# A change to a kernel

A Trainium2 kernel in raw Bass. Each change is traced through the code before it is run; then its result is given, and at the end why.

## The inputs

The reference program's inputs, by name, type and shape:

~~~text
L0_attn_hidden_states: float32 [2, 512, 256]
L0_attn_in_proj_w: float32 [1024, 256]
L0_attn_conv_w: float32 [512, 4]
L0_attn_conv_b: float32 [512]
L0_attn_x_proj_w: float32 [160, 512]
L0_attn_dt_proj_w: float32 [512, 128]
L0_attn_dt_proj_b: float32 [512]
L0_attn_A_log: float32 [512, 16]
L0_attn_D: float32 [512]
L0_attn_out_proj_w: float32 [256, 512]
L0_ffn_gate_w: float32 [64, 256]
L0_ffn_w13: float32 [64, 256, 256]
L0_ffn_w2: float32 [64, 256, 128]
~~~

## The kernel

This version passes the check below. Parts that the changes do not touch are left out, as marked.

~~~python
from contextlib import ExitStack
import concourse.bass as bass
from concourse import mybir
F32 = mybir.dt.float32
BF16 = mybir.dt.bfloat16
I32 = mybir.dt.int32
U32 = mybir.dt.uint32
ALU = mybir.AluOpType
ACT = mybir.ActivationFunctionType
AX = mybir.AxisListType
P = 128
B, L, DM = 2, 512, 256
DI, NS, DC, R = 512, 16, 4, 128
E, K, INTER = 64, 8, 128
T = B * L
NT = T // P
KD = DM // P
DT = DI // P
G = B * DT
UNITS = G * NS
TILES = T * K // P + E
# ... lines 22 to 27 stand in the diff
CW, CB, DTB, DSKIP, ALOG, NPAR = 0, DC, DC + 1, DC + 2, DC + 3, DC + 3 + NS
assert UNITS == P and TILES == 128 and NT == G and L == 512 and DM == 2 * P and 2 * INTER == DM
def program(nc, x, w_in, par, w_x, w_dt, w_out, w_gate, w_moe, out, bc_dram, slot_x, slot_y):
    with ExitStack() as ctx:
        def sb(name, shape, dt=F32):
            return ctx.enter_context(nc.sbuf_tensor(name, shape, dt))
        def sem(name):
            return ctx.enter_context(nc.semaphore(name))
        x_sb = sb("x_sb", [P, NT, DM])
# ... lines 37 to 42 left out
        bc = sb("bc", [P, NS, 2, L])
        wring = sb("wring", [P, 4, WCOL])
        prob = sb("prob", [P, NT, E])
        mask = sb("mask", [P, NT, E])
        key = sb("key", [P, NT, E])
# ... lines 48 to 64 stand in the diff
        d_col = sb("d_col", [P, G, 1])
        dtb2 = sb("dtb2", [P, DT, 1])
        stats = sb("stats", [P, NT, 6])
        mv = sb("mv", [P, NT, 2])
# ... lines 69 to 75 left out
        k8 = sb("k8", [P, NT, K])
        c8 = sb("c8", [P, NT, K])
# ... lines 78 to 83 left out
        base = sb("base", [E, 1])
        upto = sb("upto", [E, 1])
        tile_e = sb("tile_e", [1, TILES], I32)
        xg = sb("xg", [P, 2, 2, DM])
        th = sb("th", [P, 2 * INTER])
# ... lines 89 to 94 stand in the diff
        bcs = dbu
        dtr = hc
        xpad_f = xpad[:].rearrange("p b d l -> p (b d l)")[:, 0:G * L].rearrange("p (g l) -> p g l", g=G)
        z_sb = xpad_f
        sp_l = dtu
# ... lines 100 to 115 stand in the diff
        rows = [xT[:].rearrange("p k t -> p (k t)").rearrange("p (k d) -> p k d", k=K),
                win[:].rearrange("p k e -> p (k e)").rearrange("p (k d) -> p k d", k=K),
                dt_sb[:, 0:DT].rearrange("p g l -> p (g l)").rearrange("p (k d) -> p k d", k=K),
                dtu[:, 0:DT].rearrange("p g l -> p (g l)").rearrange("p (k d) -> p k d", k=K)]
# ... lines 120 to 123 left out
        def dA_light(n):
            return ROW[n % 2][:] if n % NS else dA[:, 0]
        OUT = [PS[i][:, 0:DM] for i in (4, 5, 6, 7, 1, 2, 4, 5)]
        ld_x, ld_x1, ld_gate, ld_in, ld_par, ld_wx, ld_wdt, ld_wout = map(
            sem, "ld_x ld_x1 ld_gate ld_in ld_par ld_wx ld_wdt ld_wout".split())
        consts, zset = sem("consts"), sem("zset")
        zeroed = sem("zeroed")
        ln, sd_ready = sem("ln"), sem("sd_ready")
        xt_ps, xt_ready = sem("xt_ps"), sem("xt_ready")
        pe_r, rt, ac_r = sem("pe_r"), sem("rt"), sem("ac_r")
        paired = sem("paired")
        in_ps, in_ready, in_tap = sem("in_ps"), sem("in_ready"), sem("in_tap")
        conv = [sem(f"conv{d}") for d in range(DT)]
        u_ready = sem("u_ready")
        bc_ps, bc_row, bc_st = map(sem, "bc_ps bc_row bc_st".split())
        bc_ld = [sem(f"bc_ld{q}") for q in range(NS // 4)]
        split, picked = sem("split"), sem("picked")
        row_ps = [sem("row_ps0"), sem("row_ps1")]
        row_ok = [sem("row_ok0"), sem("row_ok1")]
# ... lines 143 to 149 stand in the diff
        w_ld = [sem(f"w_ld{i}") for i in range(8)]
        y_st = [sem("y_st0"), sem("y_st1")]
        t_ok, xc_ok, gu_ok, th_ok, gt_ok, hh_ok, ye_ok, yc_ok = map(
            sem, "t_ok xc_ok gu_ok th_ok gt_ok hh_ok ye_ok yc_ok".split())
        tick = sem("tick")
        g_ld = [sem(f"g_ld{i}") for i in range(4)]
        z_ps, z_ok, c8_eq, c8_pr, c8_ok = map(sem, "z_ps z_ok c8_eq c8_pr c8_ok".split())
        dg_ok, cb_ok, cb_out, o_ps, fin, o_st = map(sem, "dg_ok cb_ok cb_out o_ps fin o_st".split())
        x_t = x.rearrange("(t p) d -> p t d", p=P)
        out_t = out.rearrange("(t p) d -> p t d", p=P)
# ... lines 160 to 181 stand in the diff
        @block.sync
        def _(sp):
            sp.dma_start(x_sb[:, 0:NT // 2], x_t[:, 0:NT // 2]).then_inc(ld_x, 16)
            sp.dma_start(x_sb[:, NT // 2:NT], x_t[:, NT // 2:NT]).then_inc(ld_x1, 16)
            sp.dma_start(wgate[:], w_gate.rearrange("(k p) e -> p k e", p=P)).then_inc(ld_gate, 16)
            sp.dma_start(win[:], w_in.rearrange("(k p) e -> p k e", p=P)).then_inc(ld_in, 16)
            sp.dma_start(pars[:], par.rearrange("(t p) n -> p t n", p=P)).then_inc(ld_par, 16)
            sp.wait_ge(zset, 1)
            n = TILES * P // ZERO_DMAS
            for i in range(ZERO_DMAS):
                sp.dma_start(slot_x[i * n:(i + 1) * n].rearrange("(p r) d -> p (r d)", p=P), zeros).then_inc(zeroed, 16)
# ... lines 193 to 199 stand in the diff
            sp.wait_ge(zeroed, 16 * ZERO_DMAS)
            sp.wait_ge(rt, RT_CUM)
            for q in range(NS // 4):
                for c in range(2):
                    sp.dma_start(bc[:, 4 * q:4 * q + 4, c], bc_v[c, 4 * q:4 * q + 4].partition_broadcast(P)).then_inc(bc_ld[q], 16)
            sp.wait_ge(rt, RT_TILE)
            for j in range(2):
                sp.sem_inc(y_st[j], 16)
            for j in (6, 7):
                sp.sem_inc(w_ld[j], 16)
            def load_w(p, i):
                for j in range(2):
                    e = sp.value_load(tile_e[0:1, bass.ds(2 * p + j, 1)], min_val=0, max_val=E - 1)
                    sp.dma_start(w_buf[2 * i + j], w_moe[bass.ds(e, 1)].rearrange("a p n -> p (a n)")).then_inc(w_ld[2 * i + j], 16)
            def load_x(p, i):
# ... lines 215 to 227 stand in the diff
                    if not last:
                        sp.wait_ge(t_ok, p + 1)
                        load_x(p + 4, i)
                    if not last or i < 2:
                        sp.wait_ge(ye_ok, p + 1 + C)
# ... lines 233 to 253 stand in the diff
        def _(pool):
            nc.gpsimd.memset(zeros, 0.0).then_inc(zset, 1)
            nc.gpsimd.memset(ones[:], 1.0).then_inc(consts, 1)
            nc.gpsimd.memset(xpad[:, :, :, 0:DC - 1], 0.0).then_inc(consts, 1)
            nc.gpsimd.iota(thr[:], [[P, 8]], base=0, channel_multiplier=0,
# ... lines 259 to 265 stand in the diff
                                    pattern=[[1, E]], channel_multiplier=-1).then_inc(consts, 1)
# ... lines 267 to 277 stand in the diff
                nc.gpsimd.tensor_tensor(dbu[:, j], at(dtu, g), bc[:, bass.ds(n, 1), 0].rearrange(
                    "p a l -> p (a l)"), ALU.mult).then_inc(dbu_ok, 1)
            def add_pair(r, j):
                pool.wait_ge(hc_ok, G1 * NS + 2 * r + 2 + C)
                pool.wait_ge(acc_ok, G1 * NS + 2 * r - 2 + C)
                nc.gpsimd.tensor_tensor(hps[j], hc[:, 0], hc[:, 1], ALU.add).then_inc(hp_ok, 1)
            def pairs(g, q):
                for i in range(2):
                    for j in range(2):
                        spread_u(g, 4 * q + 2 * i + j, j)
                    add_pair((g - G1) * QG + 2 * q + i - 1, 1 - i)
            with pool.Fori(G1, DT) as g:
# ... lines 290 to 299 stand in the diff
            pool.wait_ge(dA_ok, DT * NS)
            pool.wait_ge(dbu_ok, (DT - 1) * NS)
            pool.wait_ge(dbv_ok, NS)
            for t in range(NT):
                if t >= 4:
                    pool.wait_ge(cb_ok, K * (t - 2))
                for k in range(K):
                    pool.indirect_dma_start(
                        rows[t % 4][:, k, :], None, slot_y,
                        bass.IndirectOffsetOnAxis(ap=slot_r[:, t * K + k:t * K + k + 1], axis=0)).then_inc(g_ld[t % 4], 16)
        @block.vector
        def _(dve):
            def conv_block(d):
                dve.wait_ge(in_ready, 2 * d + 2)
                dve.wait_ge(in_tap, 2 * d + 2)
                for j in range(DC - 1):
                    if j:
                        dve.wait_ge(conv[d], j)
                    nc.vector.scalar_tensor_tensor(u[:, :, d], xpad[:, :, d, j:j + L], pars[:, d, CW + j:CW + j + 1],
                                                   u[:, :, d], ALU.mult, ALU.add).then_inc(conv[d], 1)
# ... lines 320 to 385 left out
            for i, first in enumerate((-1.0, float(LAG * P - 1))):
                nc.vector.tensor_scalar(both[i], k8f, first, None, ALU.add).then_inc(paired, 1)
# ... lines 388 to 393 left out
                nc.vector.tensor_scalar(both[i], both[i], 8, 8, ALU.logical_shift_right, ALU.logical_shift_left).then_inc(paired, 1)
            for i in range(2):
                dve.wait_ge(paired, 8 + i)
                nc.vector.tensor_tensor(half[:, i], half[:, i], place[:, i], ALU.bitwise_or).then_inc(paired, 1)
# ... lines 398 to 407 stand in the diff
                                        k8[:, t:t + 2].unsqueeze(3).broadcast_to([P, 2, K, E]), ALU.is_equal).then_inc(c8_eq, 1)
            def pick_prob(t):
                dve.wait_ge(c8_eq, t // 2 + 1)
                nc.vector.tensor_tensor(picks, picks, prob[:, t:t + 2].unsqueeze(2).broadcast_to([P, 2, K, E]),
                                        ALU.mult).then_inc(c8_pr, 1)
            def weigh(t):
                dve.wait_ge(c8_pr, t // 2 + 1)
                nc.vector.tensor_reduce(c8[:, t:t + 2], picks, AX.X, ALU.add).then_inc(c8_ok, 1)
            for t in (0, 2, 4):
                if t:
                    dve.wait_ge(c8_ok, t // 2)
# ... lines 419 to 424 stand in the diff
                nc.vector.tensor_copy(d_col[:, b * DT:(b + 1) * DT], pars[:, :, DSKIP:DSKIP + 1]).then_inc(small, 1)
            nc.vector.tensor_scalar(dtb2[:], pars[:, :, DTB:DTB + 1], 2.0, None, ALU.mult).then_inc(small, 1)
            dve.wait_ge(small, 5)
            dve.wait_ge(picked, 1)
            nc.vector.tensor_tensor(pick[:], pick[:], ident[0:3 * 2 * NS, 2 * 2 * NS:3 * 2 * NS], ALU.add).then_inc(picked, 1)
            dve.wait_ge(split, 1)
            nc.vector.tensor_tensor(rest[0:3 * 2 * NS], PS[3][0:3 * 2 * NS, :], parts[:], ALU.subtract).then_inc(split, 1)
# ... lines 432 to 476 left out
            def spread_u(g, n, j):
                dve.wait_ge(scan_ok, g * NS + n + C - 1)
                nc.vector.tensor_tensor(dbu[:, j], at(dtu, g), bc[:, bass.ds(n, 1), 0].rearrange("p a l -> p (a l)"),
                                        ALU.mult).then_inc(dbv_ok, 1)
            def scan(g, n, j, fall=None):
                s = g * NS + n
                dve.wait_ge(dA_ok, s + 1)
                dve.wait_ge(hc_ok, s + C)
                nc.vector.tensor_tensor_scan(H[:], dA[:, j] if fall is None else fall, dbu[:, j], 0.0, ALU.mult, ALU.add).then_inc(scan_ok, 1)
            def times_c(g, n, j, ring=None):
                s = g * NS + n
                dve.wait_ge(scan_ok, s + C + 1)
                nc.vector.tensor_tensor(ring[n % len(ring)] if ring else hc[:, j], H[:], bc[:, bass.ds(n, 1), 1].rearrange("p a l -> p (a l)"),
                                        ALU.mult).then_inc(hc_ok, 1)
            def finish_group(g):
                dve.wait_ge(acc_ok, (g + 1) * NS + C)
                nc.vector.scalar_tensor_tensor(at(u_g, g), at(u_g, g), at(d_col, g), Y_ACC[:], ALU.mult, ALU.add).then_inc(y_out, 1)
                dve.wait_ge(y_out, g + 2)
                nc.vector.tensor_tensor(at(u_g, g), at(u_g, g), at(z_sb, g), ALU.mult).then_inc(yz_ok, 1)
            def hidden(p, i):
                bank = GU[1 - i]
                dve.wait_ge(th_ok, p + 1)
                nc.vector.scalar_tensor_tensor(gt[:], th[:], 1.0, bank[:, 0:2 * INTER], ALU.add, ALU.mult).then_inc(gt_ok, 1)
                dve.wait_ge(ye_ok, p + C)
# ... lines 501 to 510 stand in the diff
                    if j == 0 or after is None:
# ... lines 512 to 527 stand in the diff
                        n = 4 * c + k
                        dve.wait_ge(dbu_ok, (g - G1) * NS + n + 1)
                        scan(g, n, k % 2, dA_light(n))
                        if k in (0, 3):
                            hidden(p + 3 * c + (0 if k == 0 else 2), (3 * c + (0 if k == 0 else 2)) % 2)
                        if k % 2 == 0:
                            dve.wait_ge(hp_ok, (g - G1) * QG + n // 2 + 1)
                        times_c(g, n, k % 2)
                        if k == 1:
                            hidden(p + 3 * c + 1, (3 * c + 1) % 2)
                            if c == 0:
                                finish_group(g - 1)
            def row_c(m):
                dve.wait_ge(row_ps[1], m + 1)
                dve.wait_ge(hc_ok, (DT - 1) * NS + m + 1 + C)
                nc.vector.tensor_copy(bc[:, bass.ds(m, 1), 1].rearrange("p a l -> p (a l)"), ROW[1][:]).then_inc(row_ok[1], 1)
            def heavy(q, rows):
                for j in range(2):
                    n = 2 * q + j
                    dve.wait_ge(dbu_ok, (GH - G1) * NS + n + 1)
                    scan(GH, n, j)
                    hidden(V_HEAVY + n, j)
                    if j == 0:
                        dve.wait_ge(hp_ok, (GH - G1) * QG + q + 1)
# ... lines 552 to 561 stand in the diff
                heavy(q, True)
# ... lines 563 to 597 stand in the diff
            nc.scalar.activation(sd[:], ve[:], ACT.Sqrt).then_inc(sd_ready, 1)
            for h in range(2):
                act.wait_ge(xt_ps, 2 * h + 2)
                nc.scalar.copy(xT[:, 1, h * 512:(h + 1) * 512], PS[2 * h + 1][:]).then_inc(xt_ready, 1)
# ... lines 602 to 604 left out
            nc.scalar.activation(prob[:], prob[:], ACT.Exp).then_inc(ac_r, 1)
            act.wait_ge(consts, CONSTS)
# ... lines 607 to 623 left out
            def keep_z(g):
                act.wait_ge(z_ps, g + 1)
                nc.scalar.copy(z_sb[:, g], Z_BANK[g][:]).then_inc(z_ok, 1)
            act.wait_ge(small, 5)
            for g in range(G):
                act.wait_ge(dt_ps, g + 1)
                nc.scalar.activation(sp_e[g], PS[4 + g % 4][:], ACT.Abs, bias=dtb2[:, g % DT]).then_inc(dt_abs, 1)
                act.wait_ge(dt_abs, g + 1)
                nc.scalar.activation(sp_e[g], sp_e[g], ACT.Exp, scale=-1.0).then_inc(sp_x, 1)
                if g >= 4:
                    keep_z(g - 4)
# ... lines 635 to 640 stand in the diff
            def decay(g, n, j, fall=None):
                act.wait_ge(scan_ok, g * NS + n + C - 1)
# ... lines 643 to 652 stand in the diff
                nc.scalar.copy(xTs[:, i].rearrange("p b d -> p (b d)"), XT[:]).then_inc(xc_ok, 1)
            def tanh(p, i):
                act.wait_ge(gu_ok, p + C + 1)
                act.wait_ge(hh_ok, p + C)
                nc.scalar.activation(th[:], GU[1 - i][:, 0:2 * INTER], ACT.Tanh, scale=0.5).then_inc(th_ok, 1)
            def take_y(p, i, half):
                act.wait_ge(ye_ok, p + C + 1)
                act.wait_ge(y_st[i], half * 16 + 16)
                nc.scalar.copy(ysb[:, i].rearrange("p b d -> p (b d)"), YT[:]).then_inc(yc_ok, 1)
# ... lines 662 to 666 left out
            def light(g, p, half):
                for m in range(LIGHT):
                    n = m // 3 * 4
                    take_x(p + m, m % 2)
                    if m % 3 == 0:
                        decay(g, n + 1, 1, dA_light(n + 1))
                    tanh(p + m, m % 2)
                    if m % 3 == 0:
                        decay(g, n + 2, 0, dA_light(n + 2))
                    elif m % 3 == 1:
                        decay(g, n + 3, 1, dA_light(n + 3))
                    else:
                        decay(g + (n + 4) // NS, (n + 4) % NS, 0, dA_light(n + 4))
                    take_y(p + m, m % 2, half + m // 2)
            def heavy(q, rows, after=None):
                for j in range(2):
                    n = 2 * q + j
                    take_x(V_HEAVY + n, j)
                    if j == 0:
                        decay(GH, n + 1, 1)
                    else:
                        decay(*(after or (GH, n + 1)), 0)
                    tanh(V_HEAVY + n, j)
# ... lines 690 to 699 stand in the diff
            heavy(QG - 1, True, (GH + 1, 0))
# ... lines 701 to 724 stand in the diff
                    for k in (2 * i, 2 * i + 1):
# ... lines 726 to 732 stand in the diff
        def _(pe):
            pe.wait_ge(consts, CONSTS)
            for h in range(2):
                pe.wait_ge(ln, 2 * NT + 2 + (h + 1) * NT // 2)
                for k in range(KD):
# ... lines 738 to 762 left out
            mm.then_inc(pe_r, 1)
            project_in(4)
            pe.wait_ge(rt, RT_NT)
            nc.tensor.matmul(PS[4][0:E, 0:1], tri[:], n_tile[:], start=True, stop=True).then_inc(pe_r, 1)
            project_in(5)
            pe.wait_ge(rt, RT_POS)
            for t in range(NT):
                mm = nc.tensor.transpose(PS[7][:, t * E:(t + 1) * E], cum[:, t * P:(t + 1) * P], ident[0:E, 0:E])
            mm.then_inc(pe_r, 1)
            pe.wait_ge(rt, RT_CMP)
# ... lines 773 to 778 stand in the diff
                pe.wait_ge(u_ready, k + 1)
                for b in range(B):
                    mm = nc.tensor.matmul(PS[2 + b][0:3 * 2 * NS], wx[:, k, R:], u[:, b, k], start=(k == 0), stop=(k == DT - 1))
                    if k == DT - 1:
                        mm.then_inc(bc_ps, 1)
                for b in range(B):
# ... lines 785 to 792 stand in the diff
                    pe.wait_ge(dt_max, g - 3)
                nc.tensor.matmul(PS[4 + g % 4][:], wdt[:, g % DT * P:(g % DT + 1) * P], dtr[:, g // DT],
                                 start=True, stop=True).then_inc(dt_ps, 1)
            def project_z(g):
# ... lines 797 to 801 left out
                if 4 <= g < 6:
                    pe.wait_ge(z_ok, g - 2)
# ... lines 804 to 819 left out
            pe.wait_ge(dt_max, G)
            for s_ in (gu_ok, acc_ok, ye_ok):
                pe.sem_inc(s_, C)
            pe.sem_inc(cb_ok, K)
            for c in range(2):
                pe.sem_inc(row_ok[c], 1)
            def sum_states(g, n, ring, count):
                pe.wait_ge(hc_ok, g * NS + n + C + 1)
                if n == 0:
                    pe.wait_ge(y_out, g + 1)
# ... lines 830 to 837 stand in the diff
                pe.wait_ge(xg_ld[i], O * 16 + 16)
                pe.wait_ge(xc_ok, p + C)
                for j in range(2):
                    for k in range(KD):
                        mm = nc.tensor.transpose(XT[:, (2 * j + k) * P:(2 * j + k + 1) * P],
                                                 x_buf[i][:, j, k * P:(k + 1) * P], ident[:])
                mm.then_inc(t_ok, 1)
            def gate_up(O, i):
                p = 4 * O + i
                pe.wait_ge(hh_ok, p + C - 1)
# ... lines 848 to 864 left out
            def step(O, i):
                fetch(O, i)
                gate_up(O, i)
                down(O, i)
            def sum_pair(r, j, g=None):
                pe.wait_ge(hp_ok, r + 2)
                if g is not None:
                    pe.wait_ge(y_out, g + 1)
                nc.tensor.matmul(Y_ACC[:], ident[:], hps[j], start=(g is not None), stop=True,
                                 skip_group_check=True).then_inc(acc_ok, 2)
# ... lines 875 to 878 left out
            def light(g, O):
                for m in range(LIGHT):
                    step(O + m // 4, m % 4)
                    if m % 3 != 1:
                        k = m // 3 * 2 + m % 3 // 2
                        sum_pair((g - G1) * QG + k - 1, (k + 1) % 2, g if k == 1 else None)
            def heavy(o, begin):
                for i in range(4):
                    q = 2 * o + i // 2
                    step(V_HEAVY // 4 + o, i)
                    if i % 2 == 0:
                        sum_pair((GH - G1) * QG + q - 1, (i // 2 + 1) % 2, GH if begin and i else None)
# ... lines 891 to 910 stand in the diff
                    nc.tensor.matmul(OUT[t], ident[:], x_sb[:, t], start=False, stop=False)
                    pe.wait_ge(g_ld[t % 4], (t // 4 + 1) * 16 * K)
                for k in ks:
                    pe.wait_ge(dg_ok, t * K + k + 1)
                    nc.tensor.matmul(OUT[t], diag[:, t % 2 * K + k], rows[t % 4][:, k], start=False,
                                     stop=(k == K - 1 and t < 4)).then_inc(cb_ok, 1)
            def project_out(t, k):
# ... lines 918 to 937 stand in the diff
                    if k == 0:
                        if t >= 6:
                            pe.wait_ge(cb_out, t - 5)
# ... lines 941 to 947 stand in the diff
def kernel(**inputs):
    import numpy as np
    import concourse.bacc as bacc
# ... lines 951 to 974 left out
~~~

## The check

Each version is built for the chip and then run in the instruction-level simulator with its race detector on. The run must end, and the outputs must be finite and agree with the reference within bounds. A version can fail by a data race, a semaphore race, a deadlock, NaN or inf, wrong values, a read of memory that it has not written, or a refusal by the build. The simulator fills memory that was never written with NaN and refuses most reads of bytes that still belong to an earlier tile.

## Change 1, to the kernel above

~~~diff
--- before.py
+++ after.py
@@ -22,6 +22,7 @@
 WGU = KD * 2 * INTER
 WCOL = WGU + DM
 PAIRS = TILES // 2
+EARLY = 16
 LAG = 4
 EPS = 1e-5
 C = 2
@@ -48,17 +49,21 @@
         dA = sb("dA", [P, 2, L])
         dbu = sb("dbu", [P, 2, L])
         hc = sb("hc", [P, 2, L])
-        wx = sb("wx", [P, DT, R + 3 * 2 * NS])
+        wxg = sb("wxg", [P, DT * (R + 3 * 2 * NS) + KD * E])
         parts = sb("parts", [3 * 2 * NS, L], BF16)
         pick = sb("pick", [3 * 2 * NS, 2 * NS], BF16)
         wdt = sb("wdt", [P, DI])
         wout = sb("wout", [P, DT, DM])
-        wgate = sb("wgate", [P, KD, E])
         ident = sb("ident", [P, P])
         ones = sb("ones", [P, P])
         tri = sb("tri", [E, E])
         thr = sb("thr", [E, 8])
         tau = sb("tau", [E, TILES])
+        lim = sb("lim", [K, EARLY])
+        low = sb("low", [P, K])
+        lowest = sb("lowest", [K, 1])
+        reach = sb("reach", [K, EARLY])
+        need = sb("need", [1, EARLY], I32)
         pars = sb("pars", [P, DT, NPAR])
         a_neg = sb("a_neg", [P, G, NS])
         a_pos = sb("a_pos", [P, DT, NS])
@@ -89,6 +94,8 @@
         gt = sb("gt", [P, 2 * INTER])
         hp = sb("hp", [P, L])
         PS = [ctx.enter_context(nc.psum_tensor(f"bank{i}", [P, 512], F32)) for i in range(8)]
+        wx = wxg[:, 0:DT * (R + 3 * 2 * NS)].rearrange("p (t n) -> p t n", t=DT)
+        wgate = wxg[:, DT * (R + 3 * 2 * NS):].rearrange("p (k e) -> p k e", k=KD)
         zeros = bc[:, 0:2].rearrange("p a b l -> p (a b l)")
         wflat = wring[0:E].rearrange("p a b -> p (a b)")
         cum, cmp = wflat[:, 0:T], wflat[:, T:T + TILES]
@@ -100,16 +107,14 @@
         hh = wdt[:].rearrange("p (a i) -> p a i", a=4)
         picks = xg[:].rearrange("p a j d -> p (a j d)").rearrange("p (t k e) -> p t k e", t=2, k=K)
         rest = hp
-        xTs = x_sb[:, 0:4].rearrange("p (a b) d -> p a b d", a=2)
-        ysb = x_sb[:, 4:8].rearrange("p (a b) d -> p a b d", a=2)
+        xTs = wxg[:].rearrange("p (a b d) -> p a b d", a=2, b=2)
+        ysb = wout[:].rearrange("p (a b) d -> p a b d", a=2)
         hps = [hp[:], mask[:].rearrange("p t e -> p (t e)")]
         w_all = wring[:].rearrange("p a b -> p (a b)")
         diag = w_all[:, 0:2 * K * P].rearrange("p (k q) -> p k q", k=2 * K)
         whole = [w_all[:, i * L:(i + 1) * L] for i in range(6)]
         sp_e = [dA[:, 0], dA[:, 1]] + whole
-        hc_first = whole + [wdt[:], xg[:, 0].rearrange("p j d -> p (j d)"), xg[:, 1].rearrange("p j d -> p (j d)"),
-                            wx[:].rearrange("p t n -> p (t n)")[:, 0:L]] + [
-            f[:].rearrange("p t e -> p (t e)") for f in (mask, prob, key)] + [hp[:], hc[:, 0], hc[:, 1]]
+        hc_first = [hc[:, 0], hc[:, 1]] + [f[:].rearrange("p t e -> p (t e)") for f in (prob, key)] + [dA[:, 1]] + hps[::-1]
         hc_end = [hc[:, 0], hc[:, 1], xg[:, 0].rearrange("p j d -> p (j d)"), xg[:, 1].rearrange("p j d -> p (j d)")] + [
             f[:].rearrange("p t e -> p (t e)") for f in (prob, mask, key)] + [whole[4]]
         u_g = u[:].rearrange("p b d l -> p (b d) l")
@@ -143,7 +148,8 @@
         dr_ps, dr_ready = sem("dr_ps"), sem("dr_ready")
         dt_ps, dt_abs, dt_max = sem("dt_ps"), sem("dt_abs"), sem("dt_max")
         sp_x, sp_s, sp_c, sp_ln, sp_v, a_exp, small = map(sem, "sp_x sp_s sp_c sp_ln sp_v a_exp small".split())
-        scat, ld_res = sem("scat"), sem("ld_res")
+        scat = [sem(f"scat{k}") for k in range(K)]
+        cols_ok, ld_res = sem("cols_ok"), sem("ld_res")
         dA_ok, dbu_ok, dbv_ok, scan_ok, hc_ok, hp_ok, acc_ok, y_out, yz_ok = map(
             sem, "dA_ok dbu_ok dbv_ok scan_ok hc_ok hp_ok acc_ok y_out yz_ok".split())
         xg_ld = [sem(f"xg_ld{i}") for i in range(4)]
@@ -160,22 +166,24 @@
         slot_x_t = slot_x.rearrange("(i p j) d -> i p j d", j=2, p=P)
         slot_y_t = slot_y.rearrange("(i p j) d -> i p j d", j=2, p=P)
         bc_v = bc_dram.rearrange("(c n) l -> c n l", c=2)
-        CONSTS = 6
+        CONSTS = 7
         RT_SUB, RT_PROB, RT_MAX, RT_REP, RT_MASK = 2, 5, 5 + NT, 5 + 2 * NT, 6 + 2 * NT
         RT_CUM0, RT_CUM, RT_NT, RT_BASE, RT_UPTO, RT_POS, RT_CMP, RT_KEY = range(RT_MASK + 1, RT_MASK + 9)
         RT_K8 = RT_KEY + NT
-        RT_SLOT, RT_SLOT1, RT_TILE = RT_K8 + 1, RT_K8 + 2, RT_K8 + 3
+        RT_SLOT, RT_SLOT1, RT_LOW, RT_TILE, RT_LOWEST, RT_REACH, RT_NEED = range(RT_K8 + 1, RT_K8 + 8)
         SP_STEPS = 3
-        G1, GH, G2, G3 = 1, DT - 1, G - 2, G - 1
+        G1, GH, GT, G3 = 1, DT - 1, G - 3, G - 1
         QG = NS // 2
         RING, PART = 8, 4
+        RING0, AHEAD0, LAST = len(hc_first), 4, 3 * NS
         LIGHT = 3 * QG // 2
-        V_HEAVY, V_LAST = (GH - G1) * LIGHT, (GH - G1) * LIGHT + 2 * QG
-        assert V_LAST + (G2 - GH - 1) * LIGHT == PAIRS
+        V_HEAVY, V_LAST = GH * LIGHT, GH * LIGHT + 2 * QG
+        assert V_LAST + (GT - GH - 1) * LIGHT == PAIRS and NS - AHEAD0 == LIGHT and LIGHT + 4 == EARLY
         ZERO_DMAS = 16
         Z_BANK = [PS[i] for i in (0, 1, 2, 3, 1, 2, 4, 5)]
-        PROJ = {9: (4, 0), 11: (4, 1), 13: (5, 0), 15: (5, 1), 17: (6, 0), 19: (6, 1), 21: (7, 0), 23: (7, 1),
-                25: (6, 2), 27: (7, 2), 29: (4, 2), 30: (5, 2)}
+        PROJ = {8: (4, 0), 10: (5, 0), 20: (4, 1), 22: (5, 1), 24: (6, 0), 26: (7, 0), 28: (6, 1), 30: (7, 1),
+                37: (4, 2), 39: (5, 2), 41: (6, 2), 43: (7, 2)}
+        COMB = 12
         block = ctx.enter_context(nc.Block())
         def at(t, i):
             return t[:, bass.ds(i, 1)].rearrange("p a l -> p (a l)")
@@ -193,7 +201,6 @@
                 if i == 0:
                     sp.dma_start(wx[:], w_x.rearrange("(t p) n -> p t n", p=P)).then_inc(ld_wx, 16)
                     sp.dma_start(wdt[:], w_dt).then_inc(ld_wdt, 16)
-            sp.dma_start(wout[:], w_out.rearrange("(t p) n -> p t n", p=P)).then_inc(ld_wout, 16)
             sp.wait_ge(bc_row, 1)
             sp.dma_start(bc_dram, bcs[0:2 * NS, 0]).then_inc(bc_st, 16)
             sp.wait_ge(bc_st, 16)
@@ -215,13 +222,27 @@
                 sp.dma_start(x_buf[i], slot_x_t[bass.ds(p, 1)].rearrange("a p j d -> p (a j) d")).then_inc(xg_ld[i], 16)
             def store_y(p, j):
                 sp.dma_start(slot_y_t[bass.ds(p, 1)].rearrange("a p j d -> p (a j) d"), ysb[:, j]).then_inc(y_st[j], 16)
+            def load_early(p):
+                c = sp.value_load(need[0:1, p:p + 1], min_val=1, max_val=K)
+                sp.wait_ge(cols_ok, c)
+                load_x(p, p % 4)
             sp.wait_ge(z_ps, G)
             for i in range(2):
                 load_w(i, i)
-            sp.wait_ge(scat, 16 * NT * K)
-            sp.wait_ge(acc_ok, 3 * PART + C)
-            for i in range(4):
-                load_x(i, i)
+            sp.wait_ge(rt, RT_NEED)
+            sp.wait_ge(c8_ok, NT // 2)
+            for p in range(4):
+                load_early(p)
+            sp.wait_ge(sp_v, SP_STEPS * G)
+            for p in range(LIGHT):
+                sp.wait_ge(ye_ok, p + 1 + C)
+                load_w(p + 2, (p + 2) % 4)
+                sp.wait_ge(yc_ok, p + 1 + C)
+                store_y(p, p % 2)
+                sp.wait_ge(t_ok, p + 1)
+                load_early(p + 4)
+            sp.wait_ge(cols_ok, K)
+            sp.dma_start(x_sb[:], x_t).then_inc(ld_res, 16)
             def steps(O, last=False):
                 for i in range(4):
                     p = 4 * O + i
@@ -233,21 +254,20 @@
                         load_w(p + 2, (i + 2) % 4)
                     sp.wait_ge(yc_ok, p + 1 + C)
                     store_y(p, i % 2)
-            with sp.Fori(0, PAIRS // 4 - 1) as O:
+            with sp.Fori(LIGHT // 4, PAIRS // 4 - 1) as O:
                 steps(O)
             steps(PAIRS // 4 - 1, last=True)
             for j in range(2):
                 sp.wait_ge(yc_ok, PAIRS + j + 1 + C)
                 store_y(PAIRS + j, j)
-            sp.wait_ge(gu_ok, PAIRS + 1 + C)
             for j in range(2):
                 sp.wait_ge(y_st[j], 16 * (PAIRS // 2 + 1) + 16)
-            sp.dma_start(x_sb[:], x_t).then_inc(ld_res, 16)
-            for t in range(NT):
-                if t < NT - 1:
+            sp.dma_start(wout[:], w_out.rearrange("(t p) n -> p t n", p=P)).then_inc(ld_wout, 16)
+            for t in range(NT):
+                if t < NT - 2:
                     sp.wait_ge(cb_out, t + 1)
                 else:
-                    sp.wait_ge(fin, K + 1)
+                    sp.wait_ge(fin, t - NT + 3)
                 sp.dma_start(out_t[:, t], x_sb[:, t]).then_inc(o_st, 16)
             sp.wait_ge(o_st, 16 * NT)
         @block.gpsimd
@@ -259,7 +279,9 @@
                            allow_small_or_imprecise_dtypes=True).then_inc(consts, 1)
             nc.gpsimd.iota(tau[:], [[1, TILES]], base=0, channel_multiplier=0,
                            allow_small_or_imprecise_dtypes=True).then_inc(consts, 1)
-            pool.wait_ge(consts, 4)
+            nc.gpsimd.iota(lim[:], [[2 * P, EARLY]], base=2 * P, channel_multiplier=0,
+                           allow_small_or_imprecise_dtypes=True).then_inc(consts, 1)
+            pool.wait_ge(consts, 5)
             nc.gpsimd.affine_select(out=ident[:], in_=ones[:], compare_op=ALU.is_equal, fill=0.0, base=0,
                                     pattern=[[-1, P]], channel_multiplier=1).then_inc(consts, 1)
             nc.gpsimd.affine_select(out=tri[:], in_=ones[0:E, 0:E], compare_op=ALU.is_gt, fill=0.0, base=0,
@@ -267,11 +289,19 @@
             pool.wait_ge(consts, CONSTS)
             pool.wait_ge(rt, RT_SLOT)
             pool.wait_ge(zeroed, 16 * ZERO_DMAS)
-            for t in range(NT):
-                for k in range(K):
+            def arrived(c):
+                pool.wait_ge(scat[c], 16 * NT)
+                pool.sem_inc(cols_ok, 1)
+            for c in range(K):
+                k = K - 1 - c
+                for t in range(NT):
+                    if c and t == NT // 2:
+                        arrived(c - 1)
                     pool.indirect_dma_start(
                         slot_x, bass.IndirectOffsetOnAxis(ap=slot[:, t * K + k:t * K + k + 1], axis=0),
-                        x_sb[:, t, :], None).then_inc(scat, 16)
+                        x_sb[:, t, :], None).then_inc(scat[c], 16)
+            arrived(K - 1)
+            pool.wait_ge(acc_ok, NS - 2 + C)
             def spread_u(g, n, j):
                 pool.wait_ge(scan_ok, g * NS + n + C - 1)
                 pool.sem_inc(tick, 1)
@@ -290,10 +320,10 @@
                 with pool.Fori(0, QG // 2) as q:
                     pairs(g, q)
             pool.wait_ge(row_ok[0], NS + 1)
-            with pool.Fori(DT, G2) as g:
+            with pool.Fori(DT, GT) as g:
                 with pool.Fori(0, QG // 2) as q:
                     pairs(g, q)
-            add_pair((G2 - G1) * QG - 1, 1)
+            add_pair((GT - G1) * QG - 1, 1)
             for j in range(2):
                 pool.wait_ge(y_st[j], 16 * (PAIRS // 2 + 1) + 16)
             pool.wait_ge(z_ps, G)
@@ -398,10 +428,16 @@
             for i in range(2):
                 dve.wait_ge(paired, 9 + i)
                 nc.vector.tensor_tensor(both[i], both[i], half[:, i], ALU.bitwise_or).then_inc(rt, 1)
+            nc.vector.tensor_reduce(low[:], k8[:].rearrange("p t k -> p k t"), AX.X, ALU.min).then_inc(rt, 1)
             dve.wait_ge(pe_r, 5)
             nc.vector.tensor_scalar(tile_e[:], PS[4][0:1, P:P + TILES], float(E - 1), None, ALU.min).then_inc(rt, 1)
-            for d in range(1, DT):
-                conv_block(d)
+            conv_block(1)
+            conv_block(2)
+            dve.wait_ge(pe_r, 6)
+            nc.vector.tensor_reduce(lowest[:], PS[4][0:K, 2 * P:3 * P], AX.X, ALU.min).then_inc(rt, 1)
+            dve.wait_ge(rt, RT_LOWEST)
+            nc.vector.tensor_scalar(reach[:], lim[:], lowest[:], None, ALU.is_ge).then_inc(rt, 1)
+            conv_block(3)
             nc.vector.tensor_tensor(pick[:], ident[0:3 * 2 * NS, 0:2 * NS], ident[0:3 * 2 * NS, 2 * NS:2 * 2 * NS], ALU.add).then_inc(picked, 1)
             def pick_key(t):
                 nc.vector.tensor_tensor(picks, key[:, t:t + 2].unsqueeze(2).broadcast_to([P, 2, K, E]),
@@ -419,6 +455,8 @@
                 pick_key(t)
                 pick_prob(t)
                 weigh(t)
+            dve.wait_ge(pe_r, 7)
+            nc.vector.tensor_copy(need[:], PS[4][0:1, 3 * P:3 * P + EARLY]).then_inc(rt, 1)
             dve.wait_ge(a_exp, 1)
             for b in range(B):
                 nc.vector.tensor_scalar(a_neg[:, b * DT:(b + 1) * DT], a_pos[:], -1.0, None, ALU.mult).then_inc(small, 1)
@@ -501,10 +539,10 @@
                 dve.wait_ge(gt_ok, p + 1)
                 nc.vector.scalar_tensor_tensor(hh[:, 2 - 2 * i:4 - 2 * i].rearrange("p a i -> p (a i)"), gt[:], 0.5,
                                                bank[:, 2 * INTER:4 * INTER], ALU.mult, ALU.mult).then_inc(hh_ok, 1)
-            def pair0(g, q, count, ring, after=None):
+            def pair0(g, q, count, after=None):
                 for j in range(2):
                     n = 2 * q + j
-                    if n % PART == 0 and g and (n >= RING or g == G3):
+                    if n % PART == 0 and (n >= RING or g > GT):
                         dve.wait_ge(acc_ok, g * NS + n - RING + PART + C)
                     dve.wait_ge(dbv_ok, count + n + 1)
                     scan(g, n, j)
@@ -512,16 +550,25 @@
                         spread_u(g, n + 1, 1 - j)
                     elif len(after):
                         spread_u(after[0], 0, 0)
-                    times_c(g, n, j, ring)
-            for q in range(NS // 4):
-                dve.wait_ge(bc_ld[q], 32)
-                if q == 0:
+                    times_c(g, n, j, hc_end)
+            def first(n):
+                if n % 4 == 0:
+                    dve.wait_ge(bc_ld[n // 4], 32)
+                if n == 0:
                     spread_u(0, 0, 0)
-                    pair0(0, 0, 0, hc_first)
-                else:
-                    pair0(0, 2 * q - 1, 0, hc_first)
-                    pair0(0, 2 * q, 0, hc_first)
-            pair0(0, QG - 1, 0, hc_first, ())
+                dve.wait_ge(dbv_ok, n + 1)
+                scan(0, n, n % 2, dA_light(n))
+                if n >= AHEAD0:
+                    hidden(n - AHEAD0, n % 2)
+                if n % 4 == 3 and n < NS - 1:
+                    dve.wait_ge(bc_ld[n // 4 + 1], 32)
+                if n < NS - 1:
+                    spread_u(0, n + 1, 1 - n % 2)
+                if n >= RING0:
+                    dve.wait_ge(acc_ok, n - RING0 + 1 + C)
+                times_c(0, n, n % 2, hc_first)
+            for n in range(NS):
+                first(n)
             def light(g, p):
                 for c in range(QG // 2):
                     for k in range(4):
@@ -552,10 +599,9 @@
                     times_c(GH, n, j)
                     if rows:
                         row_c(n - 2)
-            dve.wait_ge(acc_ok, 3 * PART + C)
             dve.wait_ge(z_ok, G)
             with dve.Fori(G1, GH) as g:
-                light(g, (g - G1) * LIGHT)
+                light(g, g * LIGHT)
             heavy(0, False)
             finish_group(GH - 1)
             with dve.Fori(1, QG) as q:
@@ -563,35 +609,24 @@
             for m in range(NS - 2, NS):
                 row_c(m)
             dve.wait_ge(row_ok[1], NS + 1)
-            with dve.Fori(GH + 1, G2) as g:
+            with dve.Fori(GH + 1, GT) as g:
                 light(g, (g - GH - 1) * LIGHT + V_LAST)
             hidden(PAIRS, 0)
-            spread_u(G2, 0, 0)
-            dve.wait_ge(hp_ok, (G2 - G1) * QG + 1)
+            spread_u(GT, 0, 0)
+            dve.wait_ge(hp_ok, (GT - G1) * QG + 1)
             dve.wait_ge(t_ok, PAIRS)
             dve.wait_ge(ye_ok, PAIRS + 2 + C)
-            pair0(G2, 0, NS, hc_end)
-            finish_group(G2 - 1)
-            for q in range(1, QG - 1):
-                pair0(G2, q, NS, hc_end)
-            pair0(G2, QG - 1, NS, hc_end, (G3,))
-            pair0(G3, 0, 2 * NS, hc_end)
-            finish_group(G2)
-            for q in range(1, QG - 1):
-                pair0(G3, q, 2 * NS, hc_end)
-            pair0(G3, QG - 1, 2 * NS, hc_end, ())
+            for g in range(GT, G):
+                count = (g - GT + 1) * NS
+                pair0(g, 0, count)
+                finish_group(g - 1)
+                for q in range(1, QG - 1):
+                    pair0(g, q, count)
+                pair0(g, QG - 1, count, (g + 1,) if g < G3 else ())
             finish_group(G3)
-            t = NT - 1
-            dve.wait_ge(ld_res, 16)
-            dve.wait_ge(g_ld[t % 4], (t // 4 + 1) * 16 * K)
-            for k in range(K):
-                if k:
-                    dve.wait_ge(fin, k)
-                nc.vector.scalar_tensor_tensor(x_sb[:, t], rows[t % 4][:, k], c8[:, t, k:k + 1], x_sb[:, t],
-                                               ALU.mult, ALU.add).then_inc(fin, 1)
-            dve.wait_ge(fin, K)
-            dve.wait_ge(o_ps, 4)
-            nc.vector.tensor_tensor(x_sb[:, t], x_sb[:, t], OUT[t], ALU.add).then_inc(fin, 1)
+            for t in range(NT - 2, NT):
+                dve.wait_ge(o_ps, t - 3)
+                nc.vector.tensor_copy(x_sb[:, t], OUT[t]).then_inc(fin, 1)
         @block.scalar
         def _(act):
             act.wait_ge(ln, 2 * NT + 1)
@@ -635,6 +670,8 @@
             for g in range(G):
                 act.wait_ge(sp_c, g + 1)
                 nc.scalar.activation(sp_l[:, g], sp_l[:, g], ACT.Ln).then_inc(sp_ln, 1)
+            for g in range(4, G):
+                keep_z(g)
             act.wait_ge(sp_v, SP_STEPS * 2)
             for s_ in (xc_ok, yc_ok):
                 act.sem_inc(s_, C)
@@ -643,10 +680,6 @@
                 act.sem_inc(tick, 1)
                 nc.scalar.activation(dA[:, j] if fall is None else fall, at(dt_sb, g), ACT.Exp, scale=a_neg[:, bass.ds(g, 1), bass.ds(n, 1)].rearrange(
                     "p a l -> p (a l)")).then_inc(dA_ok, 1)
-            for n in range(NS):
-                decay(0, n, n % 2)
-                if 11 <= n < 15:
-                    keep_z(n - 7)
             def take_x(p, i):
                 act.wait_ge(t_ok, p + 1)
                 act.wait_ge(gu_ok, p + C)
@@ -690,10 +723,17 @@
                     take_y(V_HEAVY + n, j, V_HEAVY // 2 + q)
                     if rows:
                         row_b(n - 2)
-            act.wait_ge(scat, 16 * NT * K)
-            decay(G1, 0, 0)
+            act.wait_ge(z_ok, G)
+            for n in range(AHEAD0 + 1):
+                decay(0, n, n % 2, dA_light(n))
+            for m in range(LIGHT):
+                n = m + AHEAD0
+                take_x(m, m % 2)
+                decay((n + 1) // NS, (n + 1) % NS, (n + 1) % 2, dA_light(n + 1))
+                tanh(m, m % 2)
+                take_y(m, m % 2, m // 2)
             with act.Fori(G1, GH) as g:
-                light(g, (g - G1) * LIGHT, (g - G1) * (LIGHT // 2))
+                light(g, g * LIGHT, g * (LIGHT // 2))
             heavy(0, False)
             with act.Fori(1, QG - 1) as q:
                 heavy(q, True)
@@ -701,24 +741,23 @@
             for m in range(NS - 2, NS):
                 row_b(m)
             act.wait_ge(row_ok[1], NS + 1)
-            with act.Fori(GH + 1, G2) as g:
+            with act.Fori(GH + 1, GT) as g:
                 light(g, (g - GH - 1) * LIGHT + V_LAST, (g - GH - 1) * (LIGHT // 2) + V_LAST // 2)
-            decay(G2, 1, 1)
+            decay(GT, 1, 1)
             tanh(PAIRS, 0)
             for j in range(2):
                 take_y(PAIRS + j, j, PAIRS // 2)
             act.wait_ge(c8_ok, NT // 2)
             act.wait_ge(ye_ok, PAIRS + 2 + C)
-            with act.Fori(1, NS // 4 + 1) as q:
+            with act.Fori(1, COMB // 2 + 1) as q:
                 for j in range(2):
-                    decay(G2, 2 * q + j, j)
+                    decay(GT, 2 * q + j, j)
             def output(t):
                 nc.scalar.copy(x_sb[:, t], OUT[t]).then_inc(cb_out, 1)
-            for t in range(NT - 1):
+            for t in range(NT):
                 for i in range(4):
-                    s = 4 * (t + 2) + i + 2
-                    if s < 2 * NS:
-                        decay(G2 + s // NS, s % NS, s % 2)
+                    s = COMB + 4 * t + i + 2
+                    decay(GT + s // NS, s % NS, s % 2)
                     if i == 1 and 1 <= t <= 4:
                         act.wait_ge(cb_ok, t * K + K)
                         output(t - 1)
@@ -726,7 +765,9 @@
                         if t:
                             act.wait_ge(cb_ok, (t - 1) * K + k + 1)
                         nc.scalar.activation(diag[:, t % 2 * K + k], ident[:], ACT.Copy, scale=c8[:, t, k:k + 1]).then_inc(dg_ok, 1)
-            for t in range(4, NT - 1):
+            for s in range(LAST - 2, LAST):
+                decay(GT + s // NS, s % NS, s % 2)
+            for t in range(4, NT - 2):
                 act.wait_ge(o_ps, t - 3)
                 output(t)
         @block.tensor
@@ -773,6 +814,8 @@
             nc.tensor.matmul(PS[4][0:1, P:P + TILES], ones[0:E, 0:1], cmp, start=True, stop=True).then_inc(pe_r, 1)
             project_in(6)
             project_in(7)
+            pe.wait_ge(rt, RT_TILE)
+            nc.tensor.transpose(PS[4][0:K, 2 * P:3 * P], low[:], ident[:]).then_inc(pe_r, 1)
             pe.wait_ge(ld_wx, 16)
             pe.wait_ge(in_tap, G)
             for k in range(DT):
@@ -785,8 +828,11 @@
                     mm = nc.tensor.matmul(PS[b][:], wx[:, k, 0:R], u[:, b, k], start=(k == 0), stop=(k == DT - 1))
                     if k == DT - 1:
                         mm.then_inc(dr_ps, 1)
+                if k == 2:
+                    pe.wait_ge(rt, RT_REACH)
+                    nc.tensor.matmul(PS[4][0:1, 3 * P:3 * P + EARLY], ones[0:K, 0:1], reach[:], start=True, stop=True).then_inc(pe_r, 1)
             pe.wait_ge(ld_wdt, 16)
-            pe.wait_ge(rt, RT_TILE)
+            pe.wait_ge(rt, RT_NEED)
             def project_dt(g):
                 pe.wait_ge(dr_ready, g // DT + 1)
                 if g >= 4:
@@ -830,8 +876,6 @@
                 mm = nc.tensor.matmul(Y_ACC[:], ident[:], ring[n % len(ring)], start=(n == 0), stop=True, skip_group_check=True)
                 if count:
                     mm.then_inc(acc_ok, count)
-            for n in range(NS - 2):
-                sum_states(0, n, hc_first, PART if n % PART == PART - 1 else 2 if n == NS - 3 else 0)
             pe.wait_ge(z_ok, G)
             def fetch(O, i):
                 p = 4 * O + i
@@ -891,20 +935,24 @@
                     if i > 1 or not begin:
                         for c in range(2):
                             row(c, 2 * q + i % 2 - 2)
+            for m in range(LIGHT):
+                step(m // 4, m % 4)
+                for n in (m + 2,) if m else range(3):
+                    sum_states(0, n, hc_first, 1)
             with pe.Fori(G1, GH) as g:
-                light(g, (g - G1) * (LIGHT // 4))
+                light(g, g * (LIGHT // 4))
             heavy(0, True)
             with pe.Fori(1, QG // 2) as o:
                 heavy(o, False)
             for m in range(NS - 2, NS):
                 row(0, m)
                 row(1, m)
-            with pe.Fori(GH + 1, G2) as g:
+            with pe.Fori(GH + 1, GT) as g:
                 light(g, (g - GH - 1) * (LIGHT // 4) + V_LAST // 4)
             pe.wait_ge(xc_ok, PAIRS + C)
             gate_up(PAIRS // 4, 0)
             down(PAIRS // 4, 0)
-            sum_pair((G2 - G1) * QG - 1, 1)
+            sum_pair((GT - G1) * QG - 1, 1)
             down(PAIRS // 4, 1)
             def combine(t, ks):
                 if ks[0] == 0:
@@ -918,20 +966,22 @@
                 b, c = t // (L // P), t % (L // P)
                 return nc.tensor.matmul(OUT[t], u[:, b, k, c * P:(c + 1) * P], wout[:, k], start=(k == 0),
                                         stop=(k == DT - 1 and t >= 4))
-            pe.wait_ge(ld_wout, 16)
-            pe.wait_ge(yz_ok, DT)
             pe.wait_ge(hh_ok, PAIRS + 1 + C)
-            for n in range(NS // 2):
-                sum_states(G2, n, hc_end, PART if n % PART == PART - 1 else 0)
-                if n == 6:
+            for s in range(LAST):
+                n, i = s % NS, s % 4
+                sum_states(GT + s // NS, n, hc_end, PART if n % PART == PART - 1 else 0)
+                if s == 4:
+                    pe.wait_ge(ld_wout, 16)
+                    pe.wait_ge(yz_ok, DT)
+                if s == 10:
                     pe.wait_ge(yc_ok, PAIRS + 2 + C)
-                for k in (n % 2 * 2, n % 2 * 2 + 1):
-                    project_out(n // 2, k)
-            pe.wait_ge(ld_res, 16)
-            for s in range(NS // 2, 2 * NS):
-                n, i = s % NS, s % 4
-                sum_states(G2 + s // NS, n, hc_end, PART if n % PART == PART - 1 else 0)
-                combine(s // 4 - 2, (2 * i, 2 * i + 1))
+                if 4 <= s < COMB:
+                    for k in (s % 2 * 2, s % 2 * 2 + 1):
+                        project_out((s - 4) // 2, k)
+                if s == COMB:
+                    pe.wait_ge(ld_res, 16)
+                if COMB <= s < COMB + 4 * NT:
+                    combine((s - COMB) // 4, (2 * i, 2 * i + 1))
                 if s in PROJ:
                     t, k = PROJ[s]
                     pe.wait_ge(yz_ok, DT + k + 1)
@@ -941,7 +991,6 @@
                         else:
                             pe.wait_ge(row_ok[t - 4], NS + 1)
                     project_out(t, k)
-            combine(NT - 2, range(K))
             pe.wait_ge(yz_ok, G)
             for t in range(4, NT):
                 project_out(t, DT - 1).then_inc(o_ps, 1)
~~~

### Trace

1. Hunks in order.
- EARLY=16 is added.
- `wx` and `wgate` become views of `wxg`. New: `lim`, `low`, `lowest`, `reach`, `need`.
- `xTs` moves to `wxg`, `ysb` to `wout`, and `hc_first` becomes seven buffers.
- `scat` is split in eight and `cols_ok` is added.
- Constants: CONSTS 7, four new RT steps, GT=5, RING0=7, new V_HEAVY, PROJ and COMB.
- SP: the `wout` load moves to the end, `load_early` is new, `ld_res` comes earlier.
- Pool: `lim`, scatter by column, wait on `acc_ok`.
- DVE: `low`, `lowest`, `reach`, `need`, `first(n)`, last groups 5 to 7, two final copies.
- ACT: `keep_z` earlier, twelve MoE steps in group 0, a longer combine.
- PE: two small products in PS[4], steps in group 0, 48 last sums.

2. Shapes. wxg holds 4*(128+96)+2*64 = 1024 columns, and `xTs` needs 2*2*256 = 1024. `ysb` over [4,256] gives the old shape. The new small tiles add 64+32+4+64+64 bytes = 228. Several buffers stand in left-out lines, so the total cannot be formed; this remains a small unknown.

3. Constants. Increments on `consts`: ones, xpad, thr, tau, lim make 5, and `pool.wait_ge(consts, 5)` matches; ident and tri make 7. On `rt`: the two `both` results give RT_SLOT and RT_SLOT1, then low, tile_e, lowest, reach, need, exactly the order of the range.

4. Is `need` right? `both[0]` is k8-1, so k8 is slot+1. Pair p covers slots below 256(p+1), and lim[p] = 256+256p, so `is_ge` holds exactly where the column's lowest slot falls in or before pair p. Columns go out as k=7,6,... Assuming `k8` is descending within a token (its producer is left out), column minima grow as k falls and the sum of `reach` is the number of scattered columns needed. The later reordering keeps bits 8 and up, so it stays inside a pair. Each column has its own semaphore with 8 DMAs and waits for the full 128, as the Trainium skill's DMA page demands, before `cols_ok` rises. Another column's completions cannot meet that wait.

5. PS[4]. The transpose of `low` follows `pe.wait_ge(rt, RT_TILE)`, so DVE has read tile_e's bank. DVE reads `lowest` after pe_r 6. PE writes `need`'s columns only after RT_REACH, and `project_dt` enters PS[4] only after RT_NEED. In the printed code, reads and writes of that bank alternate under semaphores.
Could PE and DVE block? DVE waits for pe_r 6 after conv_block(2); PE gives it after project_in(7). PE's k==2 wait needs `reach`, issued before conv_block(3), and only k==3 needs u_ready 4. No cycle is visible, though the ACT conv lines are left out.

6. Early x loads. `picks` lies in xg; SP waits `c8_ok` 4 before `load_early(0)`, which covers all four weigh steps. The other two x_buf places are left out. `load_w(2,2)` writes later buffers; SP first waits `sp_v` 24, so softplus scratch is finished. Scatters still running write rows of later pairs. Whether the detector resolves indirect rows is not shown; by actual rows the accesses are disjoint.

7. x_sb. Pool's scatters read it, and `sp.wait_ge(cols_ok, K)` precedes the reload. xTs and ysb no longer lie there. `wout` is loaded after both y_st waits, hence after the last store has read ysb; PE waits ld_wout at s==4, the first projection.

8. Group 0 ring. n=0..6 use hc0, hc1, prob, key, dA1, mask, hp. n=7 waits acc_ok 3, which is sum 0 plus C=2. n=14 goes to index 0 (hc0) and n=15 to hc1, after acc_ok 10 and 11. Add_pair(-1) sums exactly these. It writes mask, last used by n=12; Pool waited for acc_ok 16, that is sums 0 to 13. dA1 is used by n=4 and 11, while group-0 decays use dA0 and ROW, so nothing overwrites it.

9. Handshake. ACT runs decays 0 to 4, then m=0: take_x, decay 5 (needs scan 3), tanh, take_y. DVE at n=4 scans and does hidden(0), whose tanh needs gate_up(0). PE step 0 needs no sum. At n=5 hidden(1) needs step 1, after sums 0,1,2, whose products exist. Middle, n=9: hidden(5) needs step 5, after sum 6; times_c 9 needs sum 2. Last, n=15: hidden(11) needs step 11, after sum 12; times_c needs sum 8. ACT's m=11 issues decay(1,0) in dA0. No cycle.
SP's p=0 waits ye_ok 3, yc_ok 3, t_ok 1, all from step 0. Its load_early(4) depends only on scatters, which wait for nothing in the loop.

10. Group handover. `light(1)` starts at pair 12, O=3; xg_ld must be 64, which is four loads of each buffer. SP continues at O=3. V_HEAVY=36, V_LAST=52, plus 12 gives 64 pairs. The take_y halves are 6, 18 and 26, consistent.

11. PSUM in group 0. PE and ACT both wait z_ok 8 before steps and ROW writes. ACT writes ROW of one parity while DVE reads the other. The PSUM page's bank rule asks for this separation, and decay's wait on scan n-2 gives it when a bank is reused.

12. Tail ring. GT=5: pair0 for n=0..7 is guarded by hp_ok, t_ok and ye_ok 68, which covers mask's last sum_pair. For g=6, n=0 the wait is acc_ok 94 = 2+80+12, so s=8..11 are summed. dbv_ok counts 16, 32, 48 match `count`.
ACT decays: 0,1, then 2 to 13 in the loop, then 14 to 45, then 46 and 47. Complete, each once.

13. Combine. OUT[0..3] are projected at s=4..11; s==10 waits the last yc_ok before PS[7]. combine(0) begins at 12, combine(7) ends at 43. PROJ 24 puts OUT[6] into PS[4] after cb_out 1; output(0) is issued by ACT at t=1 after cb_ok 16. combine(6) starts at 36, after its start=True product. PROJ 37 needs yz_ok 7, from finish_group(6) after s=33. Diag slots wait cb_ok (t-1)*8+k+1, which with the initial 8 is combine t-2.
ACT copies t 0..5, DVE 6 and 7 after o_ps 3 and 4; SP waits fin 1 and 2. Pool's dbu_ok 48 covers groups 1 to 3 and its dbv_ok 16 covers group 0, the dtu rows it overwrites.

14. Legality. reduce, tensor_scalar with a [8,1] SBUF scalar, fp32 transpose and the copy to int32 each have at most one PSUM tensor input. Pool's iota writes SBUF. Nothing illegal is seen.

15. Weighing: no fault was found. The riskiest new access is the read of slot_x for early pairs beside running scatters, closed by `sp.wait_ge(cols_ok, c)` with `need`. Remaining doubts are the detector's treatment of indirect rows, the unseen x_buf/w_buf lines and the SBUF total. The forecast is that the version passes.

Verdict before the run: it passes the check (chance of passing: 77 in 100).

### Result

The version passed the check. It also gave the right result on a Trainium2 chip.

## Why change 1 passed

A near version failed with a data race:

~~~text
PsumBankConflict: PSUM bank conflict (core 0): PE WRITE(bank4) and the earlier DVE READ(bank4) both use PSUM bank 4, partitions 0-31, and nothing orders them: the earlier instruction is DVE instruction #83 and engine PE is only synchronized with DVE instructions through #82.
Prior Instruction I-1796 : DVE TensorScalarPtr wait:S[pe_r]>=5 out=[dt.int32@tile_e_set:[[128, 1], [1, 128]]] in=[dt.float32@bank4_set+128:[[512, 1], [1, 128]], 63] op0=AluOpType.min reverse0=False op1=AluOpType.bypass reverse1=False apply_transpose=False is_tensor_scalar_addr=False is_scalar_tensor_tensor=False is_tensor_tensor_scan=False negate_second_output=False  update:S[rt]++1
[cut]
~~~

From that version to this one:

~~~diff
--- before.py
+++ after.py
@@ -724,4 +724,5 @@
                     if rows:
                         row_b(n - 2)
+            act.wait_ge(z_ok, G)
             for n in range(AHEAD0 + 1):
                 decay(0, n, n % 2, dA_light(n))
@@ -814,5 +815,5 @@
             project_in(6)
             project_in(7)
-            pe.wait_ge(rt, RT_LOW)
+            pe.wait_ge(rt, RT_TILE)
             nc.tensor.transpose(PS[4][0:K, 2 * P:3 * P], low[:], ident[:]).then_inc(pe_r, 1)
             pe.wait_ge(ld_wx, 16)
~~~

The weak place is PSUM bank 4, which now carries two extra small products beside the `tile_e` result. DVE issues the `low` reduction, then reads the bank with `nc.vector.tensor_scalar(tile_e[:], PS[4][0:1, P:P + TILES], ...)`. PE next writes `PS[4][0:K, 2 * P:3 * P]`. The columns differ, but both touch bank 4, partitions 0-31, and the Trainium skill's PSUM page makes bank and quadrant, not address, the unit to guard. The transpose needs only `low` as data, so RT_LOW looks enough.

The passing line is `pe.wait_ge(rt, RT_TILE)`, one increment later. The near version waited for RT_LOW. Its message names the pair: DVE #83, the `tile_e` instruction with `wait:S[pe_r]>=5`, reading bank 4, and a PE write, with PE synchronized only through #82, the preceding `low` reduction. RT_TILE takes in #83. The diff's other added line, `act.wait_ge(z_ok, G)`, is a wait on ACT before the group-0 decays; it orders nothing between this DVE read and this PE write, and the message does not concern it.

After that, RT_LOWEST and RT_REACH order the `lowest` read before the `need` product, and RT_NEED orders the `need` copy before `project_dt` takes the bank. The rule comes from the page and the message. The passing version was right on a chip; the near version on a chip is not run.

The trace in hindsight. The forecast was right. Step 5 decided the case: it found that RT_TILE puts DVE's read of the bank before the transpose, though step 15 ranked the early `slot_x` reads as riskier. Step 4 rested on the left-out producer of `k8` for the descending order; step 6 on the unseen `x_buf` and `w_buf` places and on how indirect rows are judged; step 2 left the SBUF total open. The pass settles that the space suffices and that the checker accepts the early loads beside the scatters; the chip gave the right result too. The `k8` order is supported by the right values, not proved for every input.

To carry over. When a small product is added to a PSUM bank whose other columns are still being read, make its wait cover the last reader of that bank and quadrant, not only the producer of its operand.
